# A change to a kernel

A Trainium2 kernel in raw Bass. Each change is traced through the code before it is run; then its result is given, and at the end why.

## The inputs

From the reference program:

~~~python
kernel_name = 'mk_vit_tower_cls_d1_tok_img768_r4_33856c'
~~~

The reference program's inputs, by name, type and shape:

~~~text
x: float32 [64, 224, 224, 3]
cls_tok: float32 [1, 1, 192]
L0_tok_W: float32 [3840, 192]
L0_tok_b: float32 [192]
L0_attn_ww1: float32 [2304, 192]
L0_attn_ww2: float32 [192, 768]
L0_attn_bb2: float32 [192]
L0_attn_sx1: float32 []
L0_attn_zx1: float32 []
L0_attn_sw1: float32 []
L0_attn_zw1: float32 []
L0_attn_sq: float32 []
L0_attn_zq: float32 []
L0_attn_sk: float32 []
L0_attn_zk: float32 []
L0_attn_sa: float32 []
L0_attn_za: float32 []
L0_attn_sv: float32 []
L0_attn_zv: float32 []
L0_attn_sx2: float32 []
L0_attn_zx2: float32 []
L0_attn_sw2: float32 []
L0_attn_zw2: float32 []
L0_ffn_w_in: float32 [1024, 192]
L0_ffn_g_in: float32 [192]
L0_ffn_w_out: float32 [192, 512]
L0_ffn_g_out: float32 [512]
~~~

## The kernel

This version passes the check below. Parts that the changes do not touch are left out, as marked.

~~~python
import concourse.bass as bass
from concourse import mybir
from contextlib import ExitStack
def vit_tower_kernel(nc, xt, w_tok, tok_b, cls_tok, w1t, w2t, bb2, quant, w_in_t, g_in, w_out_t, g_out,
                     h_res, x_int, h_att, out):
    fp32, bf16, i16, i32 = mybir.dt.float32, mybir.dt.bfloat16, mybir.dt.int16, mybir.dt.int32
    ALU = mybir.AluOpType
    ACT = mybir.ActivationFunctionType
    AX = mybir.AxisListType
    B, N, D = out.shape
    HEADS, DH = 12, 64
    INNER = HEADS * DH
    KH = D // 2
# ... lines 14 to 18 left out
    HID = g_out.shape[0]
    PACK = 6
    LN_EPS, RMS_EPS, Q_EPS = 1e-5, 1e-6, 1e-5
    SX1, ZX1, SW1, ZW1, SQ, ZQ, SK, ZK, SA, ZA, SV, ZV, SX2, ZX2, SW2, ZW2 = range(16)
    ctx = ExitStack()
    with ctx:
        def sb(name, shape, dt):
            return ctx.enter_context(nc.sbuf_tensor(name, shape, dt))
        def sem(name):
            return ctx.enter_context(nc.semaphore(name))
        def wait(eng, s, value):
            if isinstance(value, int) and value <= 0:
                return
            eng.wait_ge(s, value)
        def wait_apart(eng, s, value):
            wait(eng, s, value)
            if not isinstance(value, int):
                eng.sem_inc(s_apart[eng.engine], 1)
        psum = ctx.enter_context(nc.psum_tensor("psum", [128, 8, 512], fp32))
        ident = sb("ident", [128, 128], bf16)
        ones = sb("ones", [128, 128], fp32)
        neg_half = sb("neg_half", [128, PACK], fp32)
# ... lines 41 to 48 left out
        F_Q, F_K, F_V, F_EXP, F_O, F_Y = range(6)
# ... lines 50 to 52 left out
        goutb = sb("goutb", [128, HID], fp32)
# ... lines 54 to 69 left out
        w1b = sb("w1b", [KH, 2, 3 * INNER], bf16)
        w2b = sb("w2b", [128, KC, D], bf16)
        winb = sb("winb", [KH, 2, 2 * HID], bf16)
# ... lines 73 to 77 left out
        xT = sb("xT", [KH, 2, N], bf16)
# ... lines 79 to 120 left out
        full = {k: sem(f"{k}_summed") for k in ("xt", "qk", "v", "o", "y")}
        evac = {k: sem(f"{k}_read") for k in ("xt", "qk", "v", "o", "y")}
# ... lines 123 to 135 left out
        s_t = {k: sem("ffn_" + k) for k in (
            "stats", "mean_var", "zc", "amax", "vareps", "x_rms", "x_step", "x_factors", "xi", "xb",
            "xT_summed", "xT_read", "hid", "silu", "y", "square", "yg", "y_amax", "yms", "y_rms", "y_step",
            "y_factors", "yi", "yb", "yT_summed", "yT_read", "o_summed", "o_ready")}
        s_t3 = [sem(f"ffn_in_{p}") for p in range(2)]
        s_t3b = [sem(f"ffn_residual_{p}") for p in range(2)]
        s_sq0 = sem("ffn_first_square")
        s_wq = sem("weights_quantised")
        s_wsc = sem("ternary_scale_step")
        s_t3o = [sem(f"ffn_stored_{p}") for p in range(2)]
# ... lines 146 to 154 left out
        def weight_of(cls, chunk):
            quadrants = [(2 * chunk + half) // 3 for half in range(2)]
# ... lines 157 to 163 left out
        def folds():
            for c in range(KC):
                halves = [(2 * c + half) // 3 for half in range(2)]
# ... lines 167 to 171 left out
                    w = [weff[p0:p1, k, c, :] for k in range(4)]
                    mix = [wmix[p0:p1, MIXED.index(c), k, :] for k in range(2)] if c in MIXED else None
                    if c in MIXED and hx == 1:
                        both, col = mix[1], mix[0]
                        same = [(w[3], w[2]), (w[1], w[0])]
                    else:
                        both, col = w[3], w[1]
                        same = [(mix[1], w[2]), (mix[0], w[0])] if mix else []
                    yield both, wraw[p0:p1, c, 0, :], by_none
                    yield w[2], both, by_col
                    yield col, both, by_row
                    for dst, src in same:
                        yield dst, src, None
# ... lines 185 to 196 stand in the diff
        def exists(b, d):
            return not isinstance(b, int) or 0 <= b + d < B
        def nth(kind, k, image):
            return PER[kind] * image + k + 1
        def bank_of(par, n):
            return 6 + (NP * par + n) % 2
        def before(b, n):
            back, m = 0, n - 2
            while back < 3:
                if m < 0:
                    back, m = back + 1, m + NP
                bb = b - back
                kind, k, d = PIECES[m]
                if exists(bb, d) and not (isinstance(bb, int) and bb < -1):
                    return kind, nth(kind, k, bb + d)
                m -= 2
            return None
        ORD = [0, 2, 1, 3]
        def images():
            return [(-1, 1), (0, 0)], [(B - 1, (B - 1) % 2), (B, B % 2)]
        U1 = 6
# ... lines 218 to 224 stand in the diff
        tin = sb("tin", [128, 2, 2, D], fp32)
        tres = sb("tres", [128, 2, 2, D], fp32)
        st3 = sb("st3", [128, 2, 2, 6], fp32)
        mv3 = sb("mv3", [128, 2, 2, 2], fp32)
# ... lines 229 to 235 stand in the diff
        yg = sb("yg", [128, 2, 2, HID], fp32)
        yi3 = sb("yi3", [128, 2, HID], i16)
        yb3 = sb("yb3", [128, 2, HID], bf16)
        yT3 = sb("yT3", [128, 2, 4, 128], bf16)
        oo = sb("oo", [128, 2, 2, D], fp32)
        pt = sb("pt", [128, 2, 2, 8, 2], fp32)
        MS, RMS, MAX, T_, A127, INV, S_, F_ = range(8)
        def val(which, par, k, rows, n=None):
            return pt[0:rows, which, par, k, 0:n]
        def pair_of(t):
            def pair(lag):
                if not isinstance(t, int):
                    return 128, 2
# ... lines 249 to 255 stand in the diff
            with eng.Fori(0, whole // 2) as i:
                for j in range(2):
                    step(2 * i + first + j, j)
            for t in range(first + whole, NPAIR + LAGS):
                step(t, t % 2)
        def pair_rows(dram, j, rows, n):
            return dram[bass.ds(j * 256, rows * n), :].rearrange("(a p) d -> p a d", p=rows)
        def loads_of(j, par):
            return 16 * ((j - par) // 2 + 1) if isinstance(j, int) else 8 * (j - par) + 16
        def over_images(eng, step):
            for b in range(-1, 3):
                step(b, b % 2)
# ... lines 268 to 272 left out
        def dst_rows(dram, y, x, half, along_x):
            t0 = 1 + y * GRID + x
            img = dram[half * HB:(half + 1) * HB, :, :]
# ... lines 276 to 279 left out
        def _(sp):
            sp.dma_start(wraw[:, :, :, :], w_tok).then_inc(s_wraw, 16)
            sp.dma_start(sc[:, :], quant.partition_broadcast(128)).then_inc(s_quant, 16)
            for dst, src in ((tokb, tok_b), (bb2b, bb2), (ginb, g_in), (goutb, g_out)):
                sp.dma_start(dst[:, :], src.partition_broadcast(128)).then_inc(s_bias, 16)
            sp.dma_start(clsb[:, :], cls_tok.partition_broadcast(B)).then_inc(s_bias, 16)
            def load_pack(i, last=False):
                for s in range(2 if last else PACK):
                    wait_apart(sp, s_emb, PACK * i + s - PACK + 1)
                    sp.dma_start(xring[:, s, :], xt[bass.ds(PACK * i + s, 1), :, :]
# ... lines 290 to 302 left out
            load_pack(LAST, last=True)
# ... lines 304 to 308 left out
            def image_step(b, par):
                nxt = 1 - par
                if exists(b, 2):
                    wait_apart(sp, full["xt"], b + 1)
                    load_xq(b + 2, par)
                if exists(b, 1):
# ... lines 315 to 318 left out
                if exists(b, -1) and not (isinstance(b, int) and b < 0):
# ... lines 320 to 328 left out
            def pair_step(t, par):
                if at := pair_of(t)(0):
                    r, n = at
                    wait_apart(sp, s_t["zc"], t - 1)
                    sp.dma_start(tin[0:r, par, 0:n, :], pair_rows(h_att, t, r, n)).then_inc(s_t3[par], 16)
            over_pairs(sp, pair_step)
            for p in range(2):
                sp.wait_ge(s_t3o[p], loads_of(NPAIR - 1 - (NPAIR - 1 - p) % 2, p))
        @block.scalar
        def _(act):
            def store(i, y, x, half, s, along_x):
                for src, dram in ((hp, h_res), (xb, x_int)):
                    act.dma_start(dst_rows(dram, y, x, half, along_x),
                                  src[:, s, :]).then_inc(s_st1, 16)
            def store_pack(i, y, x, along_x):
                act.wait_ge(s_xb, i + 1)
                act.wait_ge(s_hp, i + 1)
                for s in range(PACK):
                    g, half = s // 2, s % 2
                    if along_x:
                        store(i, y, x + 4 * g, half, s, True)
                    else:
                        store(i, y + 4 * g, x, half, s, False)
# ... lines 352 to 365 left out
            def read_piece(b, par, n):
                kind, k, d = PIECES[n]
                if not exists(b, d) or (isinstance(b, int) and b + d < 0):
# ... lines 369 to 371 left out
                if kind == "xt":
                    wait(act, full["v"], 4 * im)
                    src = psum[0:KH, bank, :].bitcast(bf16)[:, 0:2 * (N + 1)]\
                        .rearrange("p (c n) -> p c n", c=2)[:, :, 0:N]
                    act.activation(xT[:, :, :], src, ACT.Copy).then_inc(evac[kind], 1)
                elif kind == "qk":
                    if k in (0, 3):
                        wait(act, s_qkb, 2 * im - 1 + k // 3)
                    act.activation(qki[:, 2 * k:2 * k + 2, :], psum[:, bank, 0:2 * N]
                                   .rearrange("p (c n) -> p c n", c=2), ACT.Copy,
                                   scale=fac[:, F_Q:F_Q + 1] if k < 3 else fac[:, F_K:F_K + 1])\
                       .then_inc(evac[kind], 1)
                elif kind == "v":
                    t, half = k // 2, k % 2
                    r, W = TOK[t][1], INNER // 2
                    if k == 0:
                        wait(act, s_vb, im)
                    act.activation(vi[0:r, t, half * W:(half + 1) * W], psum[0:r, bank, 0:W], ACT.Copy,
                                   scale=fac[0:r, F_V:F_V + 1]).then_inc(evac[kind], 1)
                elif kind == "y":
                    r = TOK[k][1]
                    wait(act, s_h2, 2 * im - 1 + k)
                    act.activation(att[0:r, k, :], psum[0:r, bank, 0:D], ACT.Copy,
                                   scale=fac[0:r, F_Y:F_Y + 1]).then_inc(evac[kind], 1)
                else:
                    if k == 0:
                        wait(act, s_ob, im)
                    act.activation(oi[:, 2 * k:2 * k + 2, :], psum[:, bank, 0:2 * N]
                                   .rearrange("p (c n) -> p c n", c=2), ACT.Copy,
                                   scale=fac[:, F_O:F_O + 1]).then_inc(evac[kind], 1)
            act.wait_ge(s_step, CONST_STEPS)
            def image_step(b, par):
                n = 0
                for u in range(U1):
                    U = U1 * b + u
                    if exists(b, 0):
                        r = TOK[u % 2][1]
                        act.wait_ge(s_scores, U + 1)
                        wait(act, s_pi, U - 1)
                        act.activation(ex[0:r, u % 2, :, :].rearrange("p (a h) n -> p a h n", a=2),
                                       psum[0:r, 2 * (u % 2):2 * (u % 2) + 2, 0:2 * N]
                                       .rearrange("p a (h n) -> p a h n", h=2), ACT.Exp,
                                       scale=fac[0:r, F_EXP:F_EXP + 1]).then_inc(s_exp, 1)
                    if exists(b, 0) and u >= 2 or exists(b, -1) and u < 2 and not (isinstance(b, int) and b < 0):
# ... lines 416 to 418 left out
                        w = 128 if u % 2 == 0 else R1 + 1
                        act.wait_ge(s_pt, U - 1)
                        wait(act, full["o"], G - 1)
                        src = psum[:, 4 + u % 2, :].bitcast(bf16)[:, 0:8 * w]\
                            .rearrange("p (h c q) -> p h c q", h=4, c=2)[:, :, :, 0:r]
                        act.activation(pT[:, gp, :, :, t0:t0 + r], src, ACT.Copy).then_inc(s_ptr, 1)
                    for _ in SLOTS[u]:
                        read_piece(b, par, n)
                        n += 1
            over_images(act, image_step)
            def pair_step(t, par):
                pair, oth = pair_of(t), 1 - par
# ... lines 431 to 475 stand in the diff
                if at := pair(1):
                    r, n = at
                    act.wait_ge(s_t["x_factors"], t)
                    wait(act, s_t["xb"], t - 1)
                    for a in range(n):
# ... lines 481 to 494 stand in the diff
        @block.gpsimd
        def _(pool):
            nc.gpsimd.memset(ident[:, :], 0.0).then_inc(s_stepp, 1)
            nc.gpsimd.memset(ones[:, :], 1.0).then_inc(s_stepp, 1)
            nc.gpsimd.memset(neg_half[:, :], -0.5).then_inc(s_stepp, 1)
            nc.gpsimd.memset(pb[:, :, :, :], 0.0).then_inc(s_stepp, 1)
            nc.gpsimd.memset(vi[:, :, :], 0.0).then_inc(s_stepp, 1)
            pool.wait_ge(s_stepp, 5)
            nc.gpsimd.affine_select(out=ident[:, :], in_=ident[:, :], compare_op=ALU.not_equal, fill=1.0,
                                    base=0, pattern=[[-1, 128]], channel_multiplier=1).then_inc(s_stepp, 1)
            pool.wait_ge(s_wraw, 16)
            for count, (dst, one, two) in enumerate(folds()):
# ... lines 507 to 514 left out
            def pack_factors(i, k, s0, s1, r):
# ... lines 516 to 519 left out
                nc.gpsimd.tensor_tensor(rstd[0:r, s0:s1], ve[0:r, s0:s1], neg_half[0:r, s0:s1], ALU.pow)\
                    .then_inc(s_rstd, 1)
                wait_apart(pool, s_rstd, k + 1)
                nc.gpsimd.tensor_scalar(rs[0:r, s0:s1], rstd[0:r, s0:s1], inv[0:r, SX1:SX1 + 1], None, ALU.mult)\
# ... lines 524 to 536 left out
            def hin_count(image, par):
                return 32 * ((image - par) // 2 + 1) if isinstance(image, int) else 16 * (image - par) + 32
            def h2_count(image, par):
                return 32 * ((image - par) // 2) if isinstance(image, int) else 16 * (image - par)
            def image_step(b, par):
                if exists(b, -1):
                    nxt = 1 - par
                    wait_apart(pool, s_hin[nxt], hin_count(b - 1, nxt))
                    if not isinstance(b, int) or b > 2:
                        wait_apart(pool, s_h2st[nxt], h2_count(b - 1, nxt))
                    for t, (_, r) in enumerate(TOK):
                        pool.wait_ge(evac["y"], 2 * b - 1 + t)
                        nc.gpsimd.tensor_tensor(h2[0:r, nxt, t, :], hin[0:r, nxt, t, :], att[0:r, t, :], ALU.add)\
                            .then_inc(s_h2, 1)
# ... lines 551 to 564 stand in the diff
                    wait_apart(pool, s_t["mean_var"], t + 1)
                    wait_apart(pool, s_t["x_factors"], t - 1)
                    g.tensor_scalar(val(0, par, MS, r, n), mv3[0:r, par, 0:n, 1], 1.0 + RMS_EPS,
                                    LN_EPS * RMS_EPS, ALU.mult, ALU.add).then_inc(s_t["vareps"], 1)
# ... lines 569 to 581 stand in the diff
        def _(dve):
            v = nc.vector
            dve.wait_ge(s_wraw, 16)
            for k in range(1, 5):
                v.tensor_tensor(weff[:, 0, :, :], wraw[:, :, 0, :] if k == 1 else weff[:, 0, :, :],
                                wraw[:, :, k, :], ALU.add).then_inc(s_weff0, 1)
                dve.wait_ge(s_weff0, k)
            dve.wait_ge(s_quant, 16)
            n = [0]
            def const(ins):
                ins.then_inc(s_step, 1)
                n[0] += 1
                dve.wait_ge(s_step, n[0])
# ... lines 595 to 597 left out
            const(v.tensor_scalar(lo[:, :], zr[:, :], -1.0, None, ALU.mult))
            const(v.tensor_scalar(hi[:, :], zr[:, :], -1.0, 15.0, ALU.mult, ALU.add))
            def col(t, k):
                return t[:, k:k + 1]
            const(v.tensor_tensor(col(prod, 0), col(sc, SX1), col(sc, SW1), ALU.mult))
            const(v.tensor_tensor(col(fac, F_Q), col(prod, 0), col(inv, SQ), ALU.mult))
            const(v.tensor_tensor(col(fac, F_K), col(prod, 0), col(inv, SK), ALU.mult))
            const(v.tensor_tensor(col(fac, F_V), col(prod, 0), col(inv, SV), ALU.mult))
            const(v.tensor_tensor(col(prod, 1), col(sc, SQ), col(sc, SK), ALU.mult))
            const(v.tensor_scalar(col(fac, F_EXP), col(prod, 1), float(DH) ** -0.5, None, ALU.mult))
            const(v.tensor_tensor(col(prod, 2), col(sc, SA), col(sc, SV), ALU.mult))
            const(v.tensor_tensor(col(fac, F_O), col(prod, 2), col(inv, SX2), ALU.mult))
            const(v.tensor_tensor(col(fac, F_Y), col(sc, SX2), col(sc, SW2), ALU.mult))
# ... lines 611 to 616 left out
            const(v.memset(pt[...], 0.0))
# ... lines 618 to 620 left out
            def slot_stats(k, s, r, cls_row=False):
                if cls_row:
                    v.tensor_copy(hb[0:r, s, :], clsb[0:r, :]).then_inc(s_h, 1)
                else:
                    dve.wait_ge(s_emb, k + 1)
                    v.tensor_tensor(hb[0:r, s, :], psum[0:r, s, 0:D], tokb[0:r, :], ALU.add).then_inc(s_h, 1)
                dve.wait_ge(s_h, k + 1)
                v.bn_stats(st[0:r, s, :], hb[0:r, s, :]).then_inc(s_st, 1)
            def quantise(k, s0, s1, r):
                dve.wait_ge(s_rs, k + 1)
                for s in range(s0, s1):
                    ins = v.tensor_scalar(xi[0:r, s, :], hb[0:r, s, :], mv[0:r, s, 0:1], rs[0:r, s:s + 1],
                                          ALU.subtract, ALU.mult)
                ins.then_inc(s_xi, 1)
                dve.wait_ge(s_xi, k + 1)
            def pack_step(i):
                if not isinstance(i, int) or i > 0:
# ... lines 638 to 641 left out
                for s in range(PACK):
                    ins = v.bn_aggr(mv[:, s, :], st[:, s, :])
                ins.then_inc(s_mv, 1)
                quantise(i, 0, PACK, 128)
                wait(dve, s_st1, 16 * 2 * PACK * i)
# ... lines 647 to 650 left out
            def quantise_weight(n, rows, cols, dst, scale, low, high):
                v.tensor_scalar(stage_i[0:rows, 0:cols], stage[0:rows, 0:cols], scale, None, ALU.mult)\
# ... lines 653 to 655 left out
            def ternary_weight(n, k, rows, cols, dst):
                v.tensor_reduce(wsum[0:rows, k:k + 1], stage[0:rows, 0:cols], AX.X, ALU.add,
                                apply_absolute_value=True).then_inc(s_wsum, 1)
                dve.wait_ge(s_wmean, k + 1)
                v.tensor_scalar(wdeq[:, k:k + 1], psum[:, 7, k:k + 1], 1.0 / (rows * cols), Q_EPS,
                                ALU.mult, ALU.max).then_inc(s_wsc, 1)
# ... lines 662 to 665 left out
            for n_w, i in enumerate(range(P_IN, LAST)):
                pack_step(i)
                dve.wait_ge(s_stage_in, 16 * (n_w + 1))
                if n_w == 0:
                    quantise_weight(0, KH, 6 * INNER, w1b[:, :, :].rearrange("p c n -> p (c n)"),
                                    inv[0:KH, SW1:SW1 + 1], lo[0:KH, ZW1:ZW1 + 1], hi[0:KH, ZW1:ZW1 + 1])
# ... lines 672 to 674 left out
                elif n_w == 2:
                    ternary_weight(2, 0, KH, 4 * HID, winb[:, :, :].rearrange("p c n -> p (c n)"))
# ... lines 677 to 687 left out
            def image_step(b, par):
                nxt = 1 - par
                for u in range(U1):
                    U = U1 * b + u
                    p, r = u % 2, TOK[u % 2][1]
                    if exists(b, 0):
                        dve.wait_ge(s_exp, U + 1)
                        v.tensor_reduce(zsum[0:r, p, :], ex[0:r, p, :, :], AX.X, ALU.add).then_inc(s_zsum, 1)
                    if exists(b, 0 if u else -1):
                        rb = TOK[1 - p][1]
                        dve.wait_ge(s_pi, U)
                        wait(dve, s_pt, U - 3)
                        clip(pb[0:rb, (u - 1) % 3, :, 0:N], pi[0:rb, 1 - p, :, 0:N], None, rb, ZA)\
                            .then_inc(s_pb, 1)
# ... lines 702 to 708 stand in the diff
                    if u == 3 and exists(b, -1) and not (isinstance(b, int) and b < 0):
                        dve.wait_ge(evac["o"], 3 * b)
                        wait(dve, full["y"], 2 * b - 2)
                        clip(ob[:, :, 0:N], oi[:, :, :], None, 128, ZX2).then_inc(s_ob, 1)
                    if u in (3, 4) and exists(b, 1):
                        half = 0 if u == 3 else 1
                        dve.wait_ge(evac["qk"], 6 * (b + 1) + 3 * (half + 1))
                        wait(dve, s_scores, 6 * b)
                        clip(qkb[:, nxt, 6 * half:6 * half + 6, 0:N], qki[:, 6 * half:6 * half + 6, :], None,
                             128, (ZQ, ZK)[half]).then_inc(s_qkb, 1)
                    if exists(b, 0):
                        dve.wait_ge(s_zinv, U + 1)
                        v.scalar_tensor_tensor(pi[0:r, p, :, 0:N], ex[0:r, p, :, :], inv[0:r, SA:SA + 1],
                                               zinv[0:r, p, :].unsqueeze(2).to_broadcast([r, 4, N]),
                                               ALU.mult, ALU.mult).then_inc(s_pi, 1)
            over_images(dve, image_step)
            def factors(which, x, t, j, par, r, n):
                step, done = s_t[x + "_step"], s_t[x + "_factors"]
                V = lambda k: val(which, par, k, r, n)
                dve.wait_ge(s_t[x + "_rms"], j + 1)
                wait(dve, s_t[x + "_amax"] if which else s_t["amax"], j + 1)
                v.tensor_tensor(V(T_), V(RMS), V(MAX), ALU.mult).then_inc(step, 1)
                dve.wait_ge(step, 3 * j + 1)
                v.tensor_scalar(V(A127), V(T_), Q_EPS, 1.0 / 127.0, ALU.max, ALU.mult).then_inc(step, 1)
                dve.wait_ge(step, 3 * j + 2)
                v.reciprocal(V(INV), V(A127)).then_inc(step, 1)
                v.tensor_scalar(V(F_), V(A127), wdeq[0:r, which:which + 1], None, ALU.mult)
                dve.wait_ge(step, 3 * j + 3)
                v.tensor_tensor(V(S_), V(INV), V(RMS), ALU.mult).then_inc(done, 1)
            def pair_step(t, par):
                pair, oth = pair_of(t), 1 - par
                if at := pair(0):
                    r, n = at
                    dve.wait_ge(s_t3[par], loads_of(t, par))
# ... lines 743 to 752 stand in the diff
                    wait_apart(dve, s_t["stats"], t + 1)
# ... lines 754 to 761 stand in the diff
                    wait(dve, s_t["xi"], t - 1)
                    for a in range(n):
                        ins = v.scalar_tensor_tensor(zc[0:r, par, a, :], tin[0:r, par, a, :],
# ... lines 765 to 778 stand in the diff
                    dve.wait_ge(s_t["zc"], t + 1)
                    v.tensor_reduce(val(0, par, MAX, r, n), zc[0:r, par, 0:n, :], AX.X, ALU.max,
# ... lines 781 to 801 stand in the diff
                    r, n = at
                    dve.wait_ge(s_t["xi"], t)
                    wait(dve, s_t["xT_summed"], t - 1)
                    v.tensor_scalar(zb3[0:r, 0:n, :], zi3[0:r, 0:n, :], -128.0, 127.0, ALU.max, ALU.min)\
                        .then_inc(s_t["xb"], 1)
            over_pairs(dve, pair_step)
        @block.tensor
        def _(pe):
            mm = nc.tensor.matmul
            def tile(s, cls, p0, r):
                for c in range(KC):
                    last = mm(psum[p0:p0 + r, s, 0:D], xring[:, s, c * 128 + p0:c * 128 + p0 + r],
                              weight_of(cls, c), start=(c == 0), stop=(c == KC - 1))
                return last
            def pack(i, cls):
                for s in range(PACK):
                    pe.wait_ge(s_x[s], 16 * (i + 1))
                    wait(pe, s_h, PACK * (i - 1) + s + 1)
# ... lines 820 to 824 left out
            for n, cls in enumerate([TOP, BOTTOM, LEFT, RIGHT]):
                pe.wait_ge(s_weffe, FOLDS)
                pack(P_IN + n, cls)
                if n >= 2:
                    k = n - 2
                    rows = KH if k == 0 else 128
                    pe.wait_ge(s_wsum, k + 1)
                    mm(psum[:, 7, k:k + 1], ones[0:rows, :], wsum[0:rows, k:k + 1], start=True, stop=True)\
                        .then_inc(s_wmean, 1)
            for s, pair in enumerate(CORNERS):
                pe.wait_ge(s_x[s], 16 * N_PACKS)
                pe.wait_ge(s_h, PACK * (LAST - 1) + s + 1)
                for side, cls in enumerate(pair):
                    last = tile(s, cls, side * B, B)
                last.then_inc(s_emb, 1)
            pe.wait_ge(s_h, PACK * LAST + 3)
            pe.wait_ge(s_wq, 4)
            def product(b, par, n):
                kind, k, d = PIECES[n]
                if not exists(b, d) or (isinstance(b, int) and b + d < 0):
# ... lines 845 to 847 left out
                if prior := before(b, n):
                    wait(pe, evac[prior[0]], prior[1])
                if kind == "xt":
                    pe.wait_ge(s_xq[ip], xq_count(im, ip))
                    dst = psum[0:KH, bank, :].bitcast(bf16)[:, 0:2 * (N + 1)]\
                        .rearrange("p (c n) -> p c n", c=2)
                    for c in range(2):
                        for t, (t0, r) in enumerate(TOK):
                            last = nc.tensor.transpose(dst[:, c, t0:t0 + r],
                                                       xq[0:r, ip, t, c * KH:(c + 1) * KH], ident[0:r, 0:r])
                elif kind == "qk":
                    if k == 0:
                        pe.wait_ge(evac["xt"], im + 1)
                    for j in range(2):
                        ch = (2 * k + j) * 128
                        for c in range(2):
                            last = mm(psum[:, bank, j * N:(j + 1) * N], w1b[:, c, ch:ch + 128], xT[:, c, :],
                                      start=(c == 0), stop=(c == 1))
                elif kind == "v":
                    t, half = k // 2, k % 2
                    t0, r = TOK[t]
                    W = INNER // 2
                    for c in range(2):
                        last = mm(psum[0:r, bank, 0:W], xT[:, c, t0:t0 + r],
                                  w1b[:, c, 2 * INNER + half * W:2 * INNER + (half + 1) * W],
                                  start=(c == 0), stop=(c == 1))
                elif kind == "o":
# ... lines 875 to 878 left out
                    for i in range(4):
                        head, j, po = 4 * k + i, ORD.index(i), (i % 2) * DH
                        dst = psum[po:po + DH, bank, (i // 2) * N:(i // 2 + 1) * N]
                        mm(dst, vb[:, ip, 0, head * DH:(head + 1) * DH], pT[:, gp, j, 0, 0:N],
                           start=True, stop=False)
                        last = mm(dst, vb[0:R1, ip, 1, head * DH:(head + 1) * DH], pT[0:R1, gp, j, 1, 0:N],
                                  start=False, stop=True)
                else:
                    pe.wait_ge(s_ob, im + 1)
                    t0, r = TOK[k]
                    for c in range(6):
                        last = mm(psum[0:r, bank, 0:D], ob[:, c, t0:t0 + r], w2b[:, c, :],
                                  start=(c == 0), stop=(c == 5))
                last.then_inc(full[kind], 1)
            def xq_count(image, par):
                return 32 * ((image - par) // 2 + 1) if isinstance(image, int) else 16 * (image - par) + 32
            def image_step(b, par):
                n = 0
                for u in range(U1):
                    U = U1 * b + u
                    if exists(b, 0) and u >= 2 or exists(b, -1) and u < 2 and not (isinstance(b, int) and b < 0):
                        r = TOK[u % 2][1]
                        w = 128 if u % 2 == 0 else R1 + 1
                        pe.wait_ge(s_pb, U - 1)
                        wait(pe, s_ptr, U - 3)
                        dst = psum[:, 4 + u % 2, :].bitcast(bf16)[:, 0:8 * w]\
                            .rearrange("p (h c q) -> p h c q", h=4, c=2)
                        for j in range(4):
                            for c in range(2):
                                last = nc.tensor.transpose(dst[:, j, c, 0:r],
# ... lines 909 to 914 stand in the diff
                        if u == 5:
                            pe.wait_ge(s_qkb, 2 * b + 4)
                        wait(pe, s_exp, U)
                        for i in range(4):
                            head, po = 4 * (w // 2) + i, (i % 2) * DH
                            c = head // 2
                            last = mm(psum[0:r, 2 * (w % 2) + i % 2, (i // 2) * N:(i // 2 + 1) * N],
# ... lines 922 to 934 stand in the diff
                    wait(pe, s_t["xT_read"], t - 2)
                    dst = psum[0:KH, 4, :].bitcast(bf16)[:, 0:512].rearrange("p (a c n) -> p a c n", a=2, c=2)
                    for a in range(n):
                        for c in range(2):
# ... lines 939 to 969 stand in the diff
                                      start=(c == 0), stop=(c == 3))
                    last.then_inc(s_t["o_summed"], 1)
            over_pairs(pe, pair_step)
def kernel(**inputs):
    import numpy as np
    import concourse.bacc as bacc
    from concourse.bass_utils import run_bass_kernel_spmd
    x = np.asarray(inputs["x"])
    B, IMG, _, C = x.shape
    P, G = 16, 14
    D = inputs["L0_tok_W"].shape[1]
    v = x.reshape(B, G, 2, P // 2, G, 2, P // 2, C).transpose(0, 1, 4, 2, 5, 3, 6, 7).reshape(B, G, G, 768)
# ... lines 982 to 988 left out
    xt = np.concatenate(tiles).reshape(98, 128, 6, 128).transpose(0, 3, 2, 1).reshape(98, 128, 768)
# ... lines 990 to 995 left out
    arrays = {
        "xt": xt, "w_tok": w, "tok_b": inputs["L0_tok_b"], "cls_tok": np.asarray(inputs["cls_tok"]).reshape(D),
# ... lines 998 to 1007 left out
    N = G * G + 1
    h_res = nc.dram_tensor("h_res", (B, N, D), mybir.dt.float32, kind="Internal").ap()
    x_int = nc.dram_tensor("x_int", (B, N, D), mybir.dt.bfloat16, kind="Internal").ap()
    h_att = nc.dram_tensor("h_att", (B, N, D), mybir.dt.float32, kind="Internal").ap()
    out = nc.dram_tensor("out", (B, N, D), mybir.dt.float32, kind="ExternalOutput").ap()
    vit_tower_kernel(nc, *aps, h_res, x_int, h_att, out)
    r = run_bass_kernel_spmd(nc, [arrays], core_ids=[0])
    return r.results[0]["out"]
~~~

## The check

Each version is built for the chip and then run in the instruction-level simulator with its race detector on. The run must end, and the outputs must be finite and agree with the reference within bounds. A version can fail by a data race, a semaphore race, a deadlock, NaN or inf, wrong values, a read of memory that it has not written, or a refusal by the build. The simulator fills memory that was never written with NaN and refuses most reads of bytes that still belong to an earlier tile.

## Change 1, to the kernel above

~~~diff
--- before.py
+++ after.py
@@ -185,12 +185,12 @@
         FOLDS = len(list(folds()))
         def pack_rows(s, last):
             return B if last and s == 2 else 128
-        SLOTS = [[("o", 1, -1), ("xt", 0, 1)],
+        SLOTS = [[("v", 3, 0), ("o", 1, -1), ("xt", 0, 1)],
                  [("qk", 0, 1), ("qk", 1, 1), ("v", 0, 1)],
                  [("o", 2, -1), ("qk", 2, 1)],
                  [("qk", 3, 1), ("qk", 4, 1), ("qk", 5, 1)],
                  [("o", 0, 0), ("y", 0, -1)],
-                 [("y", 1, -1), ("v", 1, 1), ("v", 2, 1), ("v", 3, 1)]]
+                 [("y", 1, -1), ("v", 1, 1), ("v", 2, 1)]]
         PIECES = [p for slot in SLOTS for p in slot]
         PER = {"xt": 1, "qk": 6, "v": 4, "o": 3, "y": 2}
         NP = len(PIECES)
@@ -218,7 +218,7 @@
         NT = B * N // 128
         RT = B * N - NT * 128
         NPAIR = NT // 2 + 1
-        LAGS = 6
+        LAGS = 7
         h_att_img = h_att
         h_att = h_att.rearrange("b n d -> (b n) d")
         out = out.rearrange("b n d -> (b n) d")
@@ -229,7 +229,7 @@
         zc = sb("zc", [128, 2, 2, D], fp32)
         zi3 = sb("zi3", [128, 2, D], i16)
         zb3 = sb("zb3", [128, 2, D], bf16)
-        zT3 = sb("zT3", [KH, 2, 2, 128], bf16)
+        zT3 = sb("zT3", [KH, 2, 2, 2, 128], bf16)
         silu = sb("silu", [128, 2, HID], fp32)
         yy = sb("yy", [128, 2, HID], fp32)
         ysq = sb("ysq", [128, HID], bf16)
@@ -249,7 +249,7 @@
                 return (128, 2) if 0 <= t - lag < NPAIR - 1 else (RT, 1) if t - lag == NPAIR - 1 else None
             return pair
         def over_pairs(eng, step):
-            first = LAGS + 2
+            first = (LAGS + 3) // 2 * 2
             for t in range(first):
                 step(t, t % 2)
             whole = (NPAIR - 1 - first) // 2 * 2
@@ -431,45 +431,45 @@
                 if at := pair(2):
                     r, n = at
                     act.wait_ge(s_t["xT_summed"], t - 1)
-                    act.activation(zT3[:, 0:n, :, 0:r], psum[0:KH, 4, :].bitcast(bf16)[:, 0:512]
+                    act.activation(zT3[:, par, 0:n, :, 0:r], psum[0:KH, 4, :].bitcast(bf16)[:, 0:512]
                                    .rearrange("p (a c n) -> p a c n", a=2, c=2)[:, 0:n, :, 0:r], ACT.Copy)\
                        .then_inc(s_t["xT_read"], 1)
-                if at := pair(4):
-                    r, n = at
-                    act.wait_ge(s_t["yT_summed"], t - 3)
+                if at := pair(5):
+                    r, n = at
+                    act.wait_ge(s_t["yT_summed"], t - 4)
                     act.activation(yT3[:, 0:n, :, 0:r], psum[:, 5, :].bitcast(bf16)
                                    .rearrange("p (a c n) -> p a c n", a=2, c=4)[:, 0:n, :, 0:r], ACT.Copy)\
                        .then_inc(s_t["yT_read"], 1)
-                if at := pair(2):
-                    r, n = at
-                    for a in range(n):
-                        act.wait_ge(s_t["hid"], 2 * (t - 2) + a + 1)
-                        wait(act, s_t["y"], 2 * (t - 3) + a + 1)
+                if at := pair(3):
+                    r, n = at
+                    for a in range(n):
+                        act.wait_ge(s_t["hid"], 2 * (t - 3) + a + 1)
+                        wait(act, s_t["y"], 2 * (t - 4) + a + 1)
                         act.activation(silu[0:r, a, :], psum[0:r, 2 * a + 1, :], ACT.Silu,
-                                       scale=pt[0:r, 0, par, F_, a:a + 1]).then_inc(s_t["silu"], 1)
+                                       scale=pt[0:r, 0, oth, F_, a:a + 1]).then_inc(s_t["silu"], 1)
+                if at := pair(4):
+                    r, n = at
+                    act.wait_ge(s_t["y_factors"], t - 3)
+                    wait(act, s_t["yb"], t - 4)
+                    for a in range(n):
+                        ins = act.activation(yi3[0:r, a, :], yg[0:r, par, a, :], ACT.Copy,
+                                             scale=pt[0:r, 1, par, S_, a:a + 1])
+                    ins.then_inc(s_t["yi"], 1)
                 if at := pair(3):
                     r, n = at
-                    act.wait_ge(s_t["y_factors"], t - 2)
-                    wait(act, s_t["yb"], t - 3)
-                    for a in range(n):
-                        ins = act.activation(yi3[0:r, a, :], yg[0:r, oth, a, :], ACT.Copy,
-                                             scale=pt[0:r, 1, oth, S_, a:a + 1])
-                    ins.then_inc(s_t["yi"], 1)
-                if at := pair(2):
-                    r, n = at
-                    for a in range(n):
-                        act.wait_ge(s_t["y"], 2 * (t - 2) + a + 1)
+                    for a in range(n):
+                        act.wait_ge(s_t["y"], 2 * (t - 3) + a + 1)
                         if a == 0:
-                            wait(act, s_t["yms"], t - 3)
-                            wait(act, s_t["square"], t - 2)
+                            wait(act, s_t["yms"], t - 4)
+                            wait(act, s_t["square"], t - 3)
                         else:
-                            act.wait_ge(s_sq0, t - 1)
+                            act.wait_ge(s_sq0, t - 2)
                         ins = act.activation(ysq[0:r, :], yy[0:r, a, :], ACT.Square,
-                                             accum_out=pt[0:r, 1, par, T_, a:a + 1])
+                                             accum_out=pt[0:r, 1, oth, T_, a:a + 1])
                         if a == 0:
                             ins.then_inc(s_sq0, 1)
                     if n == 1:
-                        act.wait_ge(s_sq0, t - 1)
+                        act.wait_ge(s_sq0, t - 2)
                         act.sem_inc(s_t["square"], 1)
                     else:
                         ins.then_inc(s_t["square"], 1)
@@ -481,14 +481,14 @@
                         ins = act.activation(zi3[0:r, a, :], zc[0:r, oth, a, :], ACT.Copy,
                                              scale=pt[0:r, 0, oth, S_, a:a + 1])
                     ins.then_inc(s_t["xi"], 1)
-                if pair(3) or pair(5):
-                    wait(act, s_t["o_ready"], min(t - 4, NPAIR) if isinstance(t, int) else t - 4)
-                if at := pair(3):
-                    r, n = at
-                    act.dma_start(tres[0:r, oth, 0:n, :], pair_rows(h_att, t - 3, r, n)).then_inc(s_t3b[oth], 16)
-                if at := pair(5):
-                    r, n = at
-                    act.dma_start(pair_rows(out, t - 5, r, n), oo[0:r, oth, 0:n, :]).then_inc(s_t3o[oth], 16)
+                if pair(4) or pair(6):
+                    wait(act, s_t["o_ready"], min(t - 5, NPAIR) if isinstance(t, int) else t - 5)
+                if at := pair(4):
+                    r, n = at
+                    act.dma_start(tres[0:r, par, 0:n, :], pair_rows(h_att, t - 4, r, n)).then_inc(s_t3b[par], 16)
+                if at := pair(6):
+                    r, n = at
+                    act.dma_start(pair_rows(out, t - 6, r, n), oo[0:r, par, 0:n, :]).then_inc(s_t3o[par], 16)
             for p in range(2):
                 act.wait_ge(s_h2st[p], 32 * (B // 2))
             over_pairs(act, pair_step)
@@ -551,14 +551,14 @@
             over_images(pool, image_step)
             def pair_step(t, par):
                 pair, oth, g = pair_of(t), 1 - par, nc.gpsimd
-                if at := pair(3):
-                    r, n = at
-                    wait_apart(pool, s_t["square"], t - 2)
-                    wait_apart(pool, s_t["y_factors"], t - 4)
-                    g.tensor_scalar(val(1, oth, MS, r, n), val(1, oth, T_, r, n), 1.0 / HID, RMS_EPS,
+                if at := pair(4):
+                    r, n = at
+                    wait_apart(pool, s_t["square"], t - 3)
+                    wait_apart(pool, s_t["y_factors"], t - 5)
+                    g.tensor_scalar(val(1, par, MS, r, n), val(1, par, T_, r, n), 1.0 / HID, RMS_EPS,
                                     ALU.mult, ALU.add).then_inc(s_t["yms"], 1)
-                    pool.wait_ge(s_t["yms"], t - 2)
-                    g.tensor_tensor(val(1, oth, RMS, r, n), val(1, oth, MS, r, n), neg_half[0:r, 0:n], ALU.pow)\
+                    pool.wait_ge(s_t["yms"], t - 3)
+                    g.tensor_tensor(val(1, par, RMS, r, n), val(1, par, MS, r, n), neg_half[0:r, 0:n], ALU.pow)\
                         .then_inc(s_t["y_rms"], 1)
                 if at := pair(0):
                     r, n = at
@@ -569,13 +569,13 @@
                     pool.wait_ge(s_t["vareps"], t + 1)
                     g.tensor_tensor(val(0, par, RMS, r, n), val(0, par, MS, r, n), neg_half[0:r, 0:n], ALU.pow)\
                         .then_inc(s_t["x_rms"], 1)
-                if at := pair(2):
-                    r, n = at
-                    for a in range(n):
-                        pool.wait_ge(s_t["y"], 2 * (t - 2) + a + 1)
+                if at := pair(3):
+                    r, n = at
+                    for a in range(n):
+                        pool.wait_ge(s_t["y"], 2 * (t - 3) + a + 1)
                         if a == 0:
-                            wait(pool, s_t["yi"], t - 3)
-                        g.tensor_tensor(yg[0:r, par, a, :], yy[0:r, a, :], goutb[0:r, :], ALU.mult)\
+                            wait(pool, s_t["yi"], t - 4)
+                        g.tensor_tensor(yg[0:r, oth, a, :], yy[0:r, a, :], goutb[0:r, :], ALU.mult)\
                             .then_inc(s_t["yg"], 1)
             over_pairs(pool, pair_step)
         @block.vector
@@ -702,7 +702,7 @@
                     if exists(b, 0):
                         dve.wait_ge(s_zsum, U + 1)
                         v.reciprocal(zinv[0:r, p, :], zsum[0:r, p, :]).then_inc(s_zinv, 1)
-                    if u == 0 and exists(b, 0):
+                    if u == 1 and exists(b, 0):
                         dve.wait_ge(evac["v"], 4 * (b + 1))
                         wait(dve, full["o"], 3 * (b - 1))
                         clip(vb[:, par, :, :], vi[:, :, :], None, 128, ZV).then_inc(s_vb, 1)
@@ -743,10 +743,10 @@
                     for a in range(n):
                         ins = v.bn_stats(st3[0:r, par, a, :], tin[0:r, par, a, :])
                     ins.then_inc(s_t["stats"], 1)
-                if at := pair(3):
+                if at := pair(4):
                     rr, nn = at
-                    dve.wait_ge(s_t["yg"], 2 * (t - 3) + nn)
-                    v.tensor_reduce(val(1, oth, MAX, rr, nn), yg[0:rr, oth, 0:nn, :], AX.X, ALU.max,
+                    dve.wait_ge(s_t["yg"], 2 * (t - 4) + nn)
+                    v.tensor_reduce(val(1, par, MAX, rr, nn), yg[0:rr, par, 0:nn, :], AX.X, ALU.max,
                                     apply_absolute_value=True).then_inc(s_t["y_amax"], 1)
                 if at := pair(0):
                     r, n = at
@@ -754,8 +754,8 @@
                     for a in range(n):
                         ins = v.bn_aggr(mv3[0:r, par, a, :], st3[0:r, par, a, :])
                     ins.then_inc(s_t["mean_var"], 1)
-                if at := pair(3):
-                    factors(1, "y", t, t - 3, oth, *at)
+                if at := pair(4):
+                    factors(1, "y", t, t - 4, par, *at)
                 if at := pair(0):
                     r, n = at
                     dve.wait_ge(s_t["mean_var"], t + 1)
@@ -765,14 +765,14 @@
                                                      mv3[0:r, par, a, 0:1], ginb[0:r, :],
                                                      ALU.subtract, ALU.mult)
                     ins.then_inc(s_t["zc"], 1)
-                if at := pair(2):
+                if at := pair(3):
                     rr, nn = at
                     for a in range(nn):
-                        dve.wait_ge(s_t["silu"], 2 * (t - 2) + a + 1)
-                        wait(dve, s_t["yg"], 2 * (t - 3) + a + 1)
+                        dve.wait_ge(s_t["silu"], 2 * (t - 3) + a + 1)
+                        wait(dve, s_t["yg"], 2 * (t - 4) + a + 1)
                         if a == 0:
-                            wait(dve, s_t["square"], t - 2)
-                        v.scalar_tensor_tensor(yy[0:rr, a, :], psum[0:rr, 2 * a, :], pt[0:rr, 0, par, F_, a:a + 1],
+                            wait(dve, s_t["square"], t - 3)
+                        v.scalar_tensor_tensor(yy[0:rr, a, :], psum[0:rr, 2 * a, :], pt[0:rr, 0, oth, F_, a:a + 1],
                                                silu[0:rr, a, :], ALU.mult, ALU.mult).then_inc(s_t["y"], 1)
                 if at := pair(0):
                     r, n = at
@@ -781,21 +781,21 @@
                                     apply_absolute_value=True).then_inc(s_t["amax"], 1)
                 if at := pair(1):
                     factors(0, "x", t, t - 1, oth, *at)
-                if at := pair(4):
-                    r, n = at
-                    dve.wait_ge(s_t["o_summed"], t - 3)
-                    dve.wait_ge(s_t3b[par], loads_of(t - 4, par))
-                    if not isinstance(t, int) or t > 5:
-                        dve.wait_ge(s_t3o[par], loads_of(t - 6, par))
-                    for a in range(n):
-                        ins = v.scalar_tensor_tensor(oo[0:r, par, a, :], psum[0:r, 6, a * D:(a + 1) * D],
-                                                     pt[0:r, 1, par, F_, a:a + 1], tres[0:r, par, a, :],
+                if at := pair(5):
+                    r, n = at
+                    dve.wait_ge(s_t["o_summed"], t - 4)
+                    dve.wait_ge(s_t3b[oth], loads_of(t - 5, oth))
+                    if not isinstance(t, int) or t > 6:
+                        dve.wait_ge(s_t3o[oth], loads_of(t - 7, oth))
+                    for a in range(n):
+                        ins = v.scalar_tensor_tensor(oo[0:r, oth, a, :], psum[0:r, 6, a * D:(a + 1) * D],
+                                                     pt[0:r, 1, oth, F_, a:a + 1], tres[0:r, oth, a, :],
                                                      ALU.mult, ALU.add)
                     ins.then_inc(s_t["o_ready"], 1)
-                if at := pair(3):
-                    r, n = at
-                    dve.wait_ge(s_t["yi"], t - 2)
-                    wait(dve, s_t["yT_summed"], t - 3)
+                if at := pair(4):
+                    r, n = at
+                    dve.wait_ge(s_t["yi"], t - 3)
+                    wait(dve, s_t["yT_summed"], t - 4)
                     v.tensor_scalar(yb3[0:r, 0:n, :], yi3[0:r, 0:n, :], -128.0, 127.0, ALU.max, ALU.min)\
                         .then_inc(s_t["yb"], 1)
                 if at := pair(1):
@@ -909,6 +909,8 @@
                                                            pb[0:r, (u - 2) % 3, j, c * 128:(c + 1) * 128],
                                                            ident[0:r, 0:r])
                         last.then_inc(s_pt, 1)
+                    product(b, par, n)
+                    n += 1
                     if exists(b, 1 if u == 5 else 0):
                         w, ip = (u + 1) % U1, par if u < 5 else 1 - par
                         t0, r = TOK[w % 2]
@@ -922,13 +924,24 @@
                                       qkb[po:po + DH, ip, c, t0:t0 + r], qkb[po:po + DH, ip, 6 + c, 0:N],
                                       start=True, stop=True)
                         last.then_inc(s_scores, 1)
-                    for _ in SLOTS[u]:
+                    for _ in SLOTS[u][1:]:
                         product(b, par, n)
                         n += 1
             over_images(pe, image_step)
             pe.wait_ge(evac["y"], 2 * B)
             def pair_step(t, par):
-                pair = pair_of(t)
+                pair, oth = pair_of(t), 1 - par
+                if at := pair(3):
+                    r, n = at
+                    pe.wait_ge(s_t["xT_read"], t - 2)
+                    for a in range(n):
+                        wait(pe, s_t["y"], 2 * (t - 4) + a + 1)
+                        for half in (1, 0):
+                            for c in range(2):
+                                last = mm(psum[0:r, 2 * a + half, :], zT3[:, oth, a, c, 0:r],
+                                          winb[:, c, half * HID:(half + 1) * HID],
+                                          start=(c == 0), stop=(c == 1))
+                        last.then_inc(s_t["hid"], 1)
                 if at := pair(2):
                     r, n = at
                     pe.wait_ge(s_t["xb"], t - 1)
@@ -939,31 +952,20 @@
                             last = nc.tensor.transpose(dst[:, a, c, 0:r], zb3[0:r, a, c * KH:(c + 1) * KH],
                                                        ident[0:r, 0:r])
                     last.then_inc(s_t["xT_summed"], 1)
-                if at := pair(4):
-                    r, n = at
-                    pe.wait_ge(s_t["yb"], t - 3)
-                    wait(pe, s_t["yT_read"], t - 4)
+                if at := pair(5):
+                    r, n = at
+                    pe.wait_ge(s_t["yb"], t - 4)
+                    wait(pe, s_t["yT_read"], t - 5)
                     dst = psum[:, 5, :].bitcast(bf16).rearrange("p (a c n) -> p a c n", a=2, c=4)
                     for a in range(n):
                         for c in range(4):
                             last = nc.tensor.transpose(dst[:, a, c, 0:r], yb3[0:r, a, c * 128:(c + 1) * 128],
                                                        ident[0:r, 0:r])
                     last.then_inc(s_t["yT_summed"], 1)
-                if at := pair(2):
-                    r, n = at
-                    pe.wait_ge(s_t["xT_read"], t - 1)
-                    for a in range(n):
-                        wait(pe, s_t["y"], 2 * (t - 3) + a + 1)
-                        for half in (1, 0):
-                            for c in range(2):
-                                last = mm(psum[0:r, 2 * a + half, :], zT3[:, a, c, 0:r],
-                                          winb[:, c, half * HID:(half + 1) * HID],
-                                          start=(c == 0), stop=(c == 1))
-                        last.then_inc(s_t["hid"], 1)
-                if at := pair(4):
-                    r, n = at
-                    pe.wait_ge(s_t["yT_read"], t - 3)
-                    wait(pe, s_t["o_ready"], t - 4)
+                if at := pair(5):
+                    r, n = at
+                    pe.wait_ge(s_t["yT_read"], t - 4)
+                    wait(pe, s_t["o_ready"], t - 5)
                     for a in range(n):
                         for c in range(4):
                             last = mm(psum[0:r, 6, a * D:(a + 1) * D], yT3[:, a, c, 0:r], woutb[:, c, :],
~~~

### Trace

1. Hunks in order.
- SLOTS: `("v", 3, 1)` leaves slot 5 and becomes `("v", 3, 0)` at the head of slot 0. Touches banks 6 and 7, xT, vi.
- LAGS goes from 6 to 7. zT3 gains a parity dimension. `first` becomes `(LAGS + 3) // 2 * 2`.
- ACT pair_step: silu and square move to lag 3, yi and the tres load to lag 4, the yT read to lag 5, the store to lag 6; parities flip.
- Pool: yms/y_rms at lag 4, yg at lag 3.
- DVE: the vb clip moves from u 0 to u 1. y_amax, factors(1) and yb move to lag 4, y to lag 3, oo to lag 5.
- PE: the first product of each slot goes ahead of the scores. hid moves to lag 3 and heads the step; yT and o move to lag 5.

2. Piece numbering. New order: 0 v3, 1 o1, 2 xt, 3 qk0, 4 qk1, 5 v0, 6 o2, 7 qk2, 8 qk3, 9 qk4, 10 qk5, 11 o0, 12 y0, 13 y1, 14 v1, 15 v2. NP stays 16, so `bank_of` alternates on n. The v order per image is v0, v1, v2, v3, so `nth` stays monotone. PE calls n once before the scores and `SLOTS[u][1:]` afterwards: 16 calls, the same order as ACT's reads.

3. Does `before` name the right reader? For b=0, n=0: m=14 with back=1 gives v1 at bb=-1, evac v >= 2, correct. For n=1, v2 gives 3. For b=-1, n=2: v3 has image -1 and is rejected; bb=-2 is rejected; None. For b=B, n=1: v2 and image B do not exist; m=13 gives y1 of B-2, value 2(B-2)+2, which was the last use of bank 7. In the middle, xt waits for evac v 4b+4, the v3 just before it in bank 6. Banks are guarded.

4. Does v3 still see its xT? v3 of image b runs at step b slot 0. xT for image b+1 is written by ACT after `wait(act, full["v"], 4 * im)` = 4(b+1), which includes this v3. For image 0, v3 makes the count 4 before xT of image 1. WAR is held.

5. vi and vb. The clip at u=1 waits for `evac["v"], 4 * (b + 1)`, reached by ACT in slot 0. The next vi writer is v0 of b+1 in slot 1, with `wait(act, s_vb, im)` = b+1. ACT stops there until DVE u=1; DVE needs s_exp 6b+2, which ACT issued before that slot, and s_pi of u=0. No circle. o0 of image b, the first user of vb, is in slot 4. Its own waits are in left-out lines. The vb write waits for full o 3(b-1), image b-2, the same parity.

6. Can a product ahead of the scores lock up? The product at u=1 is qk0, waiting for xt's evacuation in ACT slot 0; ACT there needs full v, already issued by PE. The product at u=2 is o2, whose bank predecessor qk1 is read in slot 1 before ACT reaches v0. At u=3, qk3 follows o2's read in slot 2. At u=4, o0 follows qk4 in slot 3. At u=5, y1 needs ob of b-1 from DVE u=3 and o0 read in slot 4. Each ACT slot u-1 lies after exp(u-1), whose scores PE issued at u-2. Nothing needs the scores that now stand behind the product. At b=-1 the first pieces of slots 0, 2, 4 and 5 do not exist; the scores at u=5 wait for qkb 2, made at DVE u=4 from qk5 in slot 3.

7. FFN loop bounds. xt has 98*128 = 64*196 rows, so B=64; B*N=12608, NT=98, RT=64, NPAIR=50. first=10, whole=38, symbolic t is 10..47, then 48..56. first is even, so par=j matches t's parity. Symbolic t with lag 0 reaches pair 47, a full pair. The last store, pair 49, is at t=55. The o_ready wait there is min(50,50).

8. zT3. ACT writes `zT3[:, par` for pair t-2; PE reads `zT3[:, oth` for pair t-3 after xT_read >= t-2, correct. The previous reader of slot par is hid of pair t-4, PE step t-1. ACT waits xT_summed t-1, on a transpose issued later; matmuls complete in program order per the Trainium skill's TensorE page. It closes. Growth is 1 KiB per partition; the total cannot be formed.

9. F_ of which=0 is the hard one. It has two slots. At step t silu and y read slot oth for pair t-3, and `factors(0, "x", t, t - 1, oth, *at)` writes the same slot in the same step. Is the read ahead? DVE issues y before factors(0). y waits silu 2(t-3)+a+1, so both ACT reads are complete. The y read is on DVE itself, earlier; F_ is written only after waits on amax t and step 3j+2, whose instructions were queued later than y on a strict FIFO engine. Example t=10: y reads pair 7 slot 1, then pair 9 writes slot 1. At t=52 the tail pair 49 is read and no factors(0) runs. Holds. Had factors stood before y, it would have failed.

10. pt of which=1. Square writes T_[oth] for pair t-3; the last users are pair t-5. ACT has just waited y_factors t-3, which covers them. Pool's MS[par] waits y_factors t-5, pair t-6. oo reads F_[oth], pair t-5; the overwrite by pair t-3 is at step t+1, behind factors(1)'s wait on step 3j+2, whose instruction is queued later than oo on DVE.

11. yg, yy, ysq, silu. Pool writes yg[oth] for pair t-3 after yi t-4, pair t-5; that yi waited y_factors, which needed y_amax, so both readers are done. DVE writes yy after yg 2(t-4)+a+1 and square t-3. silu waits y of pair t-4. hid waits the same y, which implies that the silu reads of banks 1 and 3 ended. s_sq0 t-2 is pair t-3's own first square. For pair 49 (n=1) the wait is 50 and the square count still rises.

12. tres and oo. tres[par] for pair t-4 is written after o_ready t-5, pair t-6. DVE reads tres[oth] for pair t-5 with loads_of(t-5, oth): t=5 gives 16. oo[oth] waits from t=7 on loads_of(0,0)=16, the store of pair 0 issued at ACT t=6. Parities make j-par even everywhere.

13. Deadlock over one step t. PE: hid (y of t-4, earlier step), transpose, yT (yb of t-5, DVE step t-1), o (yT_read, which ACT does second). ACT: xT read, yT read, silu, yi (DVE factors(1), needing Pool y_rms from square t-4, ACT step t-1), square (y, needing silu), xi (x_factors, after y). DVE: y_amax, factors(1), zc, y, amax, factors(0), oo (o_summed), yb (yi), xb (xi). Pool: yms, vareps after mean_var, yg after y. No edge points backwards.

14. Phase change: PE waits evac y 2B before any FFN bank; its last evacuation follows all exp and pT reads on ACT.

15. Weighing: no fault met. The riskiest new access is the factors(0) write of F_ in the slot that silu and y read in the same step, closed by `dve.wait_ge(s_t["silu"], 2 * (t - 3) + a + 1)` and by the wait on step 3j+2, whose instruction is queued later than y on DVE. Residual doubt lies in left-out lines: waits of o, and total SBUF. The forecast is a pass.

Verdict before the run: it passes the check (chance of passing: 87 in 100).

### Result

The version passed the check.

## Why change 1 passed

A near version failed with a data race:

~~~text
RaceCondition: Single-core race (core 0)
WRITE(tin) without proper synchronization with prior op WRITE(tin) that updates ffn_in_0 to 80, but this WRITE only waited on ffn_in_0 >= 64. Both are SDMA packets (numbered per (queue, engine) ring, over the whole run, in the order their producers registered them): prior is packets on HWDGE queue of SP (qSPDynamicHW) engines 0,1,2,3,4,5,6,7,8,9,10,11,12,13,14,15 (#501 on engine 0); current is packets on HWDGE queue of SP (qSPDynamicHW) engines 0,1,2,3,4,5,6,7,8,9,10,11,12,13,14,15 (#502 on engine 0): same ring (engine 0), but no packet from #501 up to (not including) #502 carries DMB or WB, a [cut]
[cut]
~~~

From that version to this one:

~~~diff
--- before.py
+++ after.py
@@ -250,5 +250,5 @@
             return pair
         def over_pairs(eng, step):
-            first = LAGS + 2
+            first = (LAGS + 3) // 2 * 2
             for t in range(first):
                 step(t, t % 2)
~~~

The easiest place to break was the parity of the FFN loop. `LAGS` becomes 7, and the old `first = LAGS + 2` would give 9. `over_pairs` peels steps with `step(t, t % 2)`, but inside `Fori` it calls `step(2 * i + first + j, j)`, so the buffer half j agrees with t only when `first` is even.

The near version's message fits this. With `first` at 9, t=8 loads `tin` half 0 as its fifth load, taking `ffn_in_0` to 80. The first loop trip, t=9 with j=0, loads half 0 again. Its own wait, `wait_apart(sp, s_t["zc"], t - 1)`, asks only for zc 8, meaning steps 0 to 7, whose half-0 loads end at 64. Those are the 80 and 64 of the message. It names the buffer and the semaphore; the two steps follow from the counts.

`(LAGS + 3) // 2 * 2` gives 10, and gave 8 for `LAGS` 6, the same as before. The loop then runs t=10 to 47 and the tail 48 to 56, so each half is reloaded two steps later, behind the zc that read it. The rule comes from the code; the message confirms the missing order. The Trainium skill agrees that two DMAs through one engine are not ordered without a wait on the completion semaphore.

On a chip. No chip run of this version is shown, and a pass in the simulator leaves that open.

The trace in hindsight. The forecast was right. Step 7 decided it: `first=10, whole=38`, with the remark that an even `first` makes j match t's parity. It did not work out what the old formula would give. Steps 9 to 12 rely on that match for the pt, yg, tres and oo halves, and their counts recount correctly. One remark in step 9 is false: `amax` at count t comes from pair t-1, whose reduce the Vector engine queued in step t-1, before the y of step t, so that wait does not place the write of `F_` behind y. The step's conclusion stands, because y waits for both silu reads and stands ahead of `factors(0, ...)` in the same queue, and the `3j+2` instruction is queued after y. The result settles for the check both doubts left open: the waits of the o product, which stand in left-out lines, and the total SBUF space.

To carry over. When a pipeline's lag count changes and a rolled loop passes its own index as the buffer half, check that the peeled step count stays even, and compare the half used by the last peeled step with the half used by the first loop trip.
